# A change to a kernel

A Trainium2 kernel in raw Bass. Each change is traced through the code before it is run; then its result is given, and at the end why.

## The inputs

The reference program's inputs, by name, type and shape:

~~~text
x: float32 [8, 256, 256]
ctx_1024: float32 [8, 256, 256]
g_xattn: float32 [1]
g_ffn: float32 [1]
L0_xattn_Wq: float32 [256, 256]
L0_xattn_Wk: float32 [256, 256]
L0_xattn_Wv: float32 [256, 256]
L0_ffn_Wg: float32 [8, 256]
L0_ffn_W1: float32 [8, 512, 256]
L0_ffn_b1: float32 [8, 512]
L0_ffn_A1: float32 [8, 16, 256]
L0_ffn_B1: float32 [8, 512, 16]
L0_ffn_W2: float32 [8, 256, 512]
L0_ffn_b2: float32 [8, 256]
L0_ffn_A2: float32 [8, 16, 512]
L0_ffn_B2: float32 [8, 256, 16]
L0_ffn_W3: float32 [8, 512, 256]
L0_ffn_b3: float32 [8, 512]
L0_ffn_A3: float32 [8, 16, 256]
L0_ffn_B3: float32 [8, 512, 16]
~~~

## The kernel

This version passes the check below. Parts that the changes do not touch are left out, as marked.

~~~python
from contextlib import ExitStack
import numpy as np
import concourse.bass as bass
from concourse import mybir
F32 = mybir.dt.float32
F32R = mybir.dt.float32r
BF16 = mybir.dt.bfloat16
I32 = mybir.dt.int32
U32 = mybir.dt.uint32
ALU = mybir.AluOpType
ACT = mybir.ActivationFunctionType
AX = mybir.AxisListType.X
P = 128
B, S, D = 8, 256, 256
E, HID, R, K = 8, 512, 16, 2
TOK = B * S
NJ = TOK // P
CH = D // P
HC = HID // P
TPB = S // P
NT_SLOTS = TOK * K // P + E - 1
XBUF = 4
XRING = 3
KJ = K * NJ
JA = NJ - 2 * TPB
JB = NJ - JA
SPARE = JB + 1
NV = JA * K + E * SPARE
NA = NV - E * SPARE - E
KA, KB, KQ = K * JA, K * JB, 8
BRING = 3
# ... lines 32 to 35 left out
GAMMA = 0.96875
KINDS = 3
WCOL = CH * HID
UNITS = 2 * KINDS
UC = WCOL // 2
LCOL = D + HID
# ... lines 42 to 44 left out
BCOL = 2 * HID + D
# ... lines 46 to 48 left out
C_E = C_TILE + NT_SLOTS
# ... lines 50 to 52 left out
def flamingo(nc, x, ctxT, wqkv, tables, mask, gates_in, w_all, lora, biases, wgT, ident_in, consts, out):
    xn2_d = nc.dram_tensor("xn2_rows", (TOK, D + K), F32, kind="Internal").ap()
    out_rows = out.rearrange("b s d -> (b s) d")
# ... lines 56 to 58 left out
    with whole:
        def sb(stack, name, shape, dt=F32):
            return stack.enter_context(nc.sbuf_tensor(name, shape, dt))
        def sem(name):
            return whole.enter_context(nc.semaphore(name))
# ... lines 64 to 72 left out
        tab = sb(early, "tab", [P, 4, S])
        wq = sb(early, "wq", [P, 3, CH, D])
        cx = [sb(early, f"cx{p}", [P, CH, S]) for p in range(2)]
        xs0 = sb(early, "xs0", [P, TPB, D])
        xn = sb(early, "xn", [P, TPB, D])
        xnT = sb(early, "xnT", [P, CH, S])
        v0 = sb(early, "v0", [P, TPB, D])
        tA = sb(early, "tA", [P, 2, S])
        tB = sb(early, "tB", [P, 2, S])
        qT = sb(early, "qT", [P, 2, S])
        kT = sb(early, "kT", [P, 2, S])
# ... lines 84 to 89 left out
        x2 = sb(early, "x2", [P, TPB, D])
        xn2 = sb(early, "xn2", [P, TPB, D])
        xn2T = sb(early, "xn2T", [P, CH, S])
# ... lines 93 to 95 left out
        eps_t = sb(early, "eps_t", [P, 1])
# ... lines 97 to 114 left out
        INB = sb(late, "INB", [P, KB, NV], BF16); ATB = sb(late, "ATB", [P, KB, NV], BF16); PPB = sb(late, "PPB", [P, KB, NV], BF16)
        valB = sb(late, "valB", [P, NV]); viB = sb(late, "viB", [P, NV], I32); gofB = sb(late, "gofB", [P, NV]); nhB = sb(late, "nhB", [P, NV])
        dlB = sb(late, "dlB", [P, JB]); e2B = sb(late, "e2B", [P, JB]); denB = sb(late, "denB", [P, JB])
        waB = sb(late, "waB", [P, JB]); wbB = sb(late, "wbB", [P, JB])
        tiB = sb(late, "tiB", [1, E], I32); tsB = sb(late, "tsB", [1, E], I32); ntB = sb(late, "ntB", [1, E])
        cF9 = sb(late, "cF9", [1, E + 1]); tk9 = sb(late, "tk9", [1, E + 1]); tk = sb(late, "tk", [1, E])
        nb = sb(late, "nb", [1, E]); cB = sb(late, "cB", [1, E]); cBx = sb(late, "cBx", [1, E])
        d1 = sb(late, "d1", [1, E]); dD = sb(late, "dD", [1, E]); dE = sb(late, "dE", [1, E])
        ETB = sb(late, "ETB", [1, NT_SLOTS - NA, E]); PVB = sb(late, "PVB", [1, NT_SLOTS - NA, E])
        efB = sb(late, "efB", [1, NT_SLOTS - NA]); rvB = sb(late, "rvB", [1, NT_SLOTS - NA]); vfB = sb(late, "vfB", [1, NT_SLOTS - NA])
        kjB = sb(late, "kjB", [P, K, JB], BF16); c5B = sb(late, "c5B", [1, E])
        bfB = sb(late, "bfB", [1, NT_SLOTS - NA], I32)
        late.close()
        early.close()
        early.close()
        tiles = ExitStack()
        xg = [sb(tiles, f"xg{q}", [P, D + K]) for q in range(2)]
# ... lines 132 to 138 stand in the diff
        slots = ExitStack()
        INA = sb(slots, "INA", [P, KA, NV], BF16); ATA = sb(slots, "ATA", [P, KA, NV], BF16); PPA = sb(slots, "PPA", [P, KA, NV], BF16)
        BSA = sb(slots, "BSA", [P, KA // KQ, P, KQ], BF16)
        slots.close()
        xh = [sb(tiles, f"xh{p}", [P, D], F32R) for p in range(2)]
        xl = [sb(tiles, f"xl{p}", [P, D], F32R) for p in range(2)]
        xb = [sb(tiles, f"xb{p}", [P, D], BF16) for p in range(2)]
        h1 = sb(tiles, "h1", [P, HID])
        g = sb(tiles, "g", [P, HID])
        gh = sb(tiles, "gh", [P, HID], F32R); gl = sb(tiles, "gl", [P, HID], F32R)
        gb = sb(tiles, "gb", [P, HID], BF16)
        ys = [sb(tiles, f"ys{p}", [P, D]) for p in range(2)]
        first = ExitStack()
        gidxA = sb(first, "gidxA", [P, NV], I32); sidxA = sb(first, "sidxA", [P, NV], U32)
        is1A = sb(first, "is1A", [P, NV]); is0A = sb(first, "is0A", [P, NV])
        valA = sb(first, "valA", [P, NV])
        BB = [sb(first, f"BB{r}", [P, BCOL]) for r in range(BRING)]
        first.close()
        BA = sb(tiles, "BA", [P, E, BCOL])
        tiles.close()
        gidxB, sidxB = cst[:, C_TRI:C_TRI + NV].bitcast(I32), cst[:, C_TRI + NV:C_TRI + 2 * NV].bitcast(U32)
        is1B, is0B = cst[:, C_SEG:C_SEG + NV], cst[:, C_SEG + NV:C_SEG + 2 * NV]
        s_waited = sem("s_waited")
        s_kw, s_ktab, s_vtab, s_tab, s_gin, s_cst = sem("s_kw"), sem("s_ktab"), sem("s_vtab"), sem("s_tab"), sem("s_gin"), sem("s_cst")
        s_xload, s_ctx = [sem(f"s_xload{r}") for r in range(XRING)], [sem(f"s_ctx{p}") for p in range(2)]
        s_stage = [sem(f"s_stage{i}") for i in range(NSTAGE)]
        s_lraw, s_lhi, s_lround = sem("s_lraw"), sem("s_lhi"), sem("s_lround")
# ... lines 166 to 172 stand in the diff
        s_kproj, s_vproj, s_qproj = sem("s_kproj"), sem("s_vproj"), sem("s_qproj")
        s_krot, s_qrot, s_kT, s_qT, s_v = sem("s_krot"), sem("s_qrot"), sem("s_kT"), sem("s_qT"), sem("s_v")
        s_scores, s_ret, s_out, s_x2 = sem("s_scores"), sem("s_ret"), sem("s_out"), sem("s_x2")
        s_mv1, s_sd1, s_nm1, s_xn, s_xnTp, s_xnT = sem("s_mv1"), sem("s_sd1"), sem("s_nm1"), sem("s_xn"), sem("s_xnTp"), sem("s_xnT")
        s_mv2, s_sd2, s_nm2, s_xn2, s_xn2Tp, s_xn2T = (sem("s_mv2"), sem("s_sd2"), sem("s_nm2"), sem("s_xn2"), sem("s_xn2Tp"),
                                                 sem("s_xn2T"))
        s_logit, s_L = sem("s_logit"), sem("s_L")
        s_ln = sem("s_ln")
        s_top, s_two = sem("s_top"), sem("s_two")
        s_r = sem("s_r")
        s_bb, s_ba = [sem(f"s_bb{r}") for r in range(BRING)], [sem(f"s_ba{x}") for x in range(E)]
        s_h1b, s_h3b, s_b2g = sem("s_h1b"), sem("s_h3b"), sem("s_b2g")
        s_fixed, s_grid = sem("s_fixed"), sem("s_grid")
        s_oh, s_H, s_rank, s_slots = sem("s_oh"), sem("s_H"), sem("s_rank"), sem("s_slots")
        s_ind, s_bs, s_hi, s_pp = sem("s_ind"), sem("s_bs"), sem("s_hi"), sem("s_pp")
        s_rows, s_routed, s_eid, s_col = sem("s_rows"), sem("s_routed"), sem("s_eid"), sem("s_col")
        s_e2, s_dl, s_w = sem("s_e2"), sem("s_dl"), sem("s_w")
        s_gates, s_gates_d, s_g0, s_gs = sem("s_gates"), sem("s_gates_d"), sem("s_g0"), sem("s_gs")
        s_xg = [sem(f"s_xg{q}") for q in range(XBUF)]
        s_xT, s_xh, s_xl, s_xb = sem("s_xT"), sem("s_xh"), sem("s_xl"), sem("s_xb")
        s_h1, s_h3, s_silu, s_g = sem("s_h1"), sem("s_h3"), sem("s_silu"), sem("s_g")
        s_gT, s_gh, s_gl, s_gb = sem("s_gT"), sem("s_gh"), sem("s_gl"), sem("s_gb")
        s_y, s_ys = sem("s_y"), sem("s_ys")
        s_scat = [sem(f"s_scat{p}") for p in range(2)]
# ... lines 197 to 203 left out
        def tile_steps(engine, step):
            for i in range(NT_SLOTS):
                step(i, i % XBUF, i == 0, i + 1 < NT_SLOTS)
        def half(s, u):
            return (s - u) // 2
# ... lines 209 to 217 left out
        lA = [(k * LCOL, k * LCOL + (D if k < 2 else HID)) for k in range(KINDS)]
        lB = [(lA[k][1], (k + 1) * LCOL) for k in range(KINDS)]
        spare_w = WH[:, (E - 1) * KINDS * WCOL:E * KINDS * WCOL]
        class carve:
            at = 0
        def spare(n, dt):
            words = -(-n * (2 if dt == BF16 else 4) // 32) * 8
            part = spare_w[:, carve.at:carve.at + words].bitcast(dt)
            carve.at += words
# ... lines 227 to 242 left out
        viA, gofA, nhA = spare(NV, I32), spare(NV, F32), spare(NV, F32)
        kj1 = spare(KJ, BF16)
        junk, junk2 = spare(1, F32), spare(1, F32)
        kjA = spare(KA * NV, BF16).rearrange("p (w v) -> p w v", v=NV)
        slots_x = spare(P * KQ, BF16).rearrange("p (s w) -> p s w", w=KQ)
        w_dst = lambda t, e, m: t[:, bass.ds((e * UNITS + m) * UC, UC)]
        @block.sync
        def _(sp):
            def load_x(t):
                r = t % XRING
                pos_wait(sp, s_x2, t - XRING + 1)
# ... lines 254 to 279 left out
            def load_weights(s, u, kind):
                for m in (2 * kind, 2 * kind + 1):
                    pos_wait(sp, s_wl, s * UNITS + m - NSTAGE + 1)
                    b = (u * UNITS + m) % NSTAGE
# ... lines 284 to 299 left out
            def turn(t, u, more=True, units=True):
                if more:
# ... lines 302 to 304 left out
                if more:
# ... lines 306 to 312 left out
                load_weights(0, 0, kind)
            for t in range(2, B):
                turn(t, t % 2)
            turn(B, 0, more=False)
            def load_biases(i):
                r = i % BRING
                if i == 0:
                    sp.wait_ge(s_eid, 1)
                e = sp.value_load(eid[0:1, i:i + 1], min_val=0, max_val=E - 1)
                if i == 0:
                    sp.wait_ge(s_scores, B)
                elif i == 1:
                    sp.wait_ge(s_out, B)
                    sp.wait_ge(s_xg[0], 16)
# ... lines 327 to 333 stand in the diff
                if i > BRING:
                    sp.wait_ge(s_scat[(i - BRING - 1) % 2], 16 * ((i - BRING - 1) // 2 + 1))
                sp.dma_start(BB[r][:], biases[bass.ds(e, 1), :].to_broadcast([P, BCOL])).then_inc(s_bb[r], 16)
# ... lines 337 to 342 stand in the diff
            for i in range(2, NA):
                load_biases(i)
            for ex in range(E):
                i = NA + ex
                if ex == 0:
                    sp.wait_ge(s_eid, 2)
                    sp.wait_ge(s_routed, 2)
                    sp.wait_ge(s_gates_d, 32)
                if ex == E - TURN:
                    sp.wait_ge(s_h3b, NA)
                    sp.wait_ge(s_b2g, NA)
                sp.wait_ge(s_scat[(i - BRING - 1) % 2], 16 * ((i - BRING - 1) // 2 + 1))
                sp.dma_start(BA[:, (ex + TURN) % E, :], biases[ex:ex + 1, :].to_broadcast([P, BCOL])).then_inc(s_ba[ex], 16)
            sp.wait_ge(s_scat[0], 16 * ((NT_SLOTS + 1) // 2))
            sp.wait_ge(s_scat[1], 16 * (NT_SLOTS // 2))
        @block.tensor
        def _(pe):
# ... lines 360 to 365 left out
            def unit(s, u, m):
                kind, n = m // 2, s * UNITS + m
# ... lines 368 to 375 left out
                else:
                    for h in range(2):
                        c = 2 * (m % 2) + h
                        last = nc.tensor.matmul(pW[m % 2][:, h * D:(h + 1) * D], L[:, c * P:(c + 1) * P], L[:, HID:LCOL],
                                                start=True, stop=True)
                last.then_inc(s_unit, 1)
            def transposes(src, sig, dst=pT):
                for t in range(TPB):
                    for c in range(CH):
                        last = nc.tensor.transpose(dst[:, c * S + t * P:c * S + (t + 1) * P], src[:, t, c * P:(c + 1) * P],
                                                   ident[:])
                last.then_inc(sig, 1)
            def scores(s):
                pe.wait_ge(s_kT, 2 * s)
                pe.wait_ge(s_qT, 2 * s)
                for kb in range(TPB):
                    o, n = kb * S, S - kb * P
                    for m in range(2):
                        last = nc.tensor.matmul(pS[:, o:o + n], kT[:, m, kb * P:(kb + 1) * P], qT[:, m, kb * P:S],
# ... lines 395 to 404 left out
            def attend(s, vv):
                pe.wait_ge(s_ret, s)
                pe.wait_ge(s_v, s)
                pos_wait(pe, s_x2, s - 1)
# ... lines 409 to 412 left out
            def step(s, u, two, three):
# ... lines 414 to 417 left out
                pe.wait_ge(s_ctx[u], 16 * (half(s, u) + 1))
                pos_wait(pe, s_krot, s)
                for m in range(2):
                    for c in range(CH):
                        last = nc.tensor.matmul(pK[:, m * S:(m + 1) * S], wq[:, 1, c, m * P:(m + 1) * P], cx[u][:, c, :],
                                                start=(c == 0), stop=(c == CH - 1))
                last.then_inc(s_kproj, 1)
                if three:
                    pe.wait_ge(s_xn2, s - 1)
                    transposes(xn2, s_xn2Tp)
# ... lines 428 to 447 left out
                for m in range(2):
                    for c in range(CH):
                        last = nc.tensor.matmul(pQ[:, m * S:(m + 1) * S], wq[:, 0, c, m * P:(m + 1) * P], xnT[:, c, :],
# ... lines 451 to 467 left out
            pe.wait_ge(s_xn2, B - 1)
            transposes(xn2, s_xn2Tp)
# ... lines 470 to 472 left out
            for c in range(KA // KQ):
# ... lines 474 to 476 left out
                for w in range(KQ):
                    kj = c * KQ + w
                    nc.tensor.matmul(pK[:, P:P + NV], BSA[:, c, :, w], ATA[:, kj, :], start=(kj == 0), stop=False)
                    last = nc.tensor.matmul(pK[:, P:P + NV], BSA[:, c, :, w], PPA[:, kj, :], start=False, stop=(kj == KA - 1))
# ... lines 481 to 486 left out
            def x_transposes(i, q):
                pe.wait_ge(s_xg[q], 16 * ((i - q) // XBUF + 1))
# ... lines 489 to 495 left out
            def up(dst, i, p, e, kind, sig):
                pos_wait(pe, s_h1b if kind == 0 else s_h3b, i)
                for part, (lhs, W, ready) in enumerate(((xh, WH, s_xh), (xl, WH, s_xl), (xb, WL, s_xb))):
                    if kind == 0:
                        pe.wait_ge(ready, i + 1)
                    for c in range(CH):
                        last = nc.tensor.matmul(dst[:, :], lhs[p][:, c * P:(c + 1) * P],
                                                W[:, bass.ds(e * (UNITS * UC) + (2 * kind + c) * UC, HID)],
# ... lines 504 to 510 left out
            def down(i, e):
                pos_wait(pe, s_ys, i)
                for part, (lhs, W, ready) in enumerate(((gh, WH, s_gh), (gl, WH, s_gl), (gb, WL, s_gb))):
                    pe.wait_ge(ready, i + 1)
                    for c in range(HC):
                        last = nc.tensor.matmul(pY[:, 0:D], lhs[:, c * P:(c + 1) * P],
                                                W[:, bass.ds(e * (UNITS * UC) + 4 * UC + c * D, D)],
                                                start=(part == 0 and c == 0), stop=(part == 2 and c == HC - 1))
                last.then_inc(s_y, 1)
            regs = [pe.alloc_register(f"expert{q}") for q in range(XBUF)]
            def expert(q):
                return pe.snap(regs[q], min_val=0, max_val=E - 1)
            def read_expert(i, q):
                if i in (0, NA):
                    pe.wait_ge(s_eid, 1 if i < NA else 2)
                pe.reg_load(regs[q], eid[0:1, i:i + 1])
            def tile(i, q, first, more):
                p = q % 2
                up(pH1, i, p, expert(q), 0, s_h1)
                if not first:
# ... lines 531 to 536 stand in the diff
                if not first:
                    if i == 1:
                        pe.wait_ge(s_wl, (E - 1) * UNITS)
                    down(i - 1, expert((q - 1) % XBUF))
                if i == 0:
                    unit(E - 1, 1, 2)
                    unit(E - 1, 1, 3)
                if i == 1:
                    unit(E - 1, 1, 4)
                    unit(E - 1, 1, 5)
                    pe.wait_ge(s_xn2, B)
                    transposes(xn2, s_xn2Tp, pO)
                if i == 2:
                    logits(B - 1, pO)
                if i == 4:
                    pe.wait_ge(s_top, 2 * B)
                    ranks(2, pO, trimB[:], onesB[:], HB[:].rearrange("p e j -> p (e j)"), HSB[:].rearrange("p e j -> p (e j)"))
                if i == SAFE - 1:
                    pe.wait_ge(s_wl, E * UNITS)
                if i == 8:
                    pe.wait_ge(s_hi, KA // KQ + 1)
                    pe.wait_ge(s_pp, KA // KQ + 1)
                    pe.wait_ge(s_bs, KA // KQ + 1)
                    for w in range(KB):
                        nc.tensor.matmul(pW[0][:, 0:NV], BSB[:, w, :], ATB[:, w, :], start=(w == 0), stop=False)
                        last_slot = nc.tensor.matmul(pW[0][:, 0:NV], BSB[:, w, :], PPB[:, w, :], start=False, stop=(w == KB - 1))
                    last_slot.then_inc(s_slots, 1)
# ... lines 564 to 570 stand in the diff
            down(NT_SLOTS - 1, expert((NT_SLOTS - 1) % XBUF))
        @block.scalar
        def _(act):
            act.dma_start(gin[:], gates_in).then_inc(s_gin, 16)
            act.wait_ge(s_gin, 16)
            nc.scalar.activation(tg[:], gin[:], ACT.Tanh).then_inc(s_tg, 1)
            act.wait_ge(s_eps, 1)
            def store_factors(part):
                act.wait_ge(s_lhi, 1)
                if part > 0:
                    act.wait_ge(s_lround, part)
                    act.wait_ge(s_lrest[part - 1], KINDS)
                act.dma_start(lora_rows[:, part, :], lpart[part][KEPT * R:E * R, :].bitcast(F32)).then_inc(s_lstore, 16)
            def round_factors():
                act.wait_ge(s_lraw, 16)
                nc.scalar.activation(lpart[0], lraw, ACT.Copy).then_inc(s_lhi, 1)
            def pair_factors():
                for part, cols in ((1, lB), (2, lA)):
                    for a, b in cols:
                        last = nc.scalar.activation(lpart[part][:, a:b], lraw[:, a:b], ACT.Copy)
                    last.then_inc(s_lround, 1)
            def weight_hi(s, u, m):
                act.wait_ge(s_add, s * UNITS + m + 1)
                nc.scalar.activation(w_dst(WH, s, m), stage[(u * UNITS + m) % NSTAGE][:], ACT.Copy).then_inc(s_wh, 1)
            def normal(src, rs, nm, dst, sig):
                for t in range(TPB):
                    last = nc.scalar.activation(dst[:, t, :], src[:, t, :], ACT.Identity, scale=rs[:, t:t + 1],
                                                bias=nm[:, t:t + 1])
                last.then_inc(sig, 1)
            def first_two(b):
                act.wait_ge(s_top, 2 * b + 2)
                nc.scalar.activation(M2[:, b * TPB:(b + 1) * TPB, :], M8[:, :, 0:K], ACT.Copy).then_inc(s_two, 1)
                nc.scalar.activation(idxf[:, :, b * TPB:(b + 1) * TPB], I8[:, :, 0:K].rearrange("p t k -> p k t"), ACT.Copy
                                     ).then_inc(s_two, 1)
            def copy_xn2T(src):
                nc.scalar.activation(xn2T[:].rearrange("p c t -> p (c t)"), src[:, :], ACT.Copy).then_inc(s_xn2T, 1)
            def store_rows(b):
# ... lines 608 to 615 stand in the diff
            def gates(n, wa, wb, j0, j1):
                act.wait_ge(s_w, n + 1)
                for k, w in enumerate((wa, wb)):
                    nc.scalar.activation(gate[:, j0:j1, k], w, ACT.Copy, scale=tg[:, 1:2]).then_inc(s_gates, 1)
                act.wait_ge(s_gates, K * n)
                act.dma_start(xn2_d[j0 * P:j1 * P, D:D + K].rearrange("(j p) k -> p j k", p=P), gate[:, j0:j1, :]
                              ).then_inc(s_gates_d, 16)
            def step(s, u, two, three):
                hi = lambda *ms: [weight_hi(s - 1, 1 - u, m) for m in ms]
                if three:
                    act.wait_ge(s_xn2Tp, s - 1)
                    copy_xn2T(pT)
                act.wait_ge(s_mv1, s + 1)
                nc.scalar.activation(sd1[:], mv1[:, :, 1], ACT.Sqrt, bias=eps_t[:]).then_inc(s_sd1, 1)
                act.wait_ge(s_nm1, s + 1)
# ... lines 631 to 637 left out
                nc.scalar.activation(xnT[:].rearrange("p c t -> p (c t)"), pT[:, :], ACT.Copy).then_inc(s_xnT, 1)
# ... lines 639 to 641 left out
                if s == B - 2:
                    act.wait_ge(s_cst, 16)
                    act.wait_ge(s_lstore, 3 * 16)
                    nc.scalar.activation(trimA, cst[:, C_TRI:C_TRI + P], ACT.Copy, scale=1.0, bias=-1.0).then_inc(s_fixed, 1)
                    nc.scalar.activation(onesA, cst[:, C_TRI:C_TRI + P], ACT.Copy, scale=0.0, bias=1.0).then_inc(s_fixed, 1)
                    nc.scalar.activation(HA, cst[:, C_TRI:C_TRI + P], ACT.Copy, scale=0.0, bias=0.0).then_inc(s_fixed, 1)
                    nc.scalar.activation(F9, cst[:, C_E:C_E + E + 1], ACT.Copy, scale=0.0, bias=0.0).then_inc(s_fixed, 1)
                    nc.scalar.activation(c5, cst[:, C_E:C_E + E], ACT.Copy, scale=float(SPARE), bias=float(SPARE)).then_inc(s_fixed, 1)
                    nc.scalar.activation(kj1, cst[:, C_HI:C_HI + KJ], ACT.Copy, scale=float(P), bias=float(P)).then_inc(s_fixed, 1)
                if s == B - 1:
                    nc.scalar.activation(slots_x, cst[:, C_IOTA:C_IOTA + P].unsqueeze(2).to_broadcast([P, P, KQ]), ACT.Copy
                                         ).then_inc(s_grid, 1)
                if two:
# ... lines 655 to 657 left out
                    if s == B - 1:
# ... lines 659 to 661 left out
                        nc.scalar.activation(denA, e2A, ACT.Copy, scale=1.0, bias=1.0).then_inc(s_e2, 1)
                    act.wait_ge(s_nm2, s)
                    normal(x2, rs2, nm2, xn2, s_xn2)
                act.wait_ge(s_vproj, s + 1)
                nc.scalar.activation(v[u][:].rearrange("p t d -> p (t d)"), pV[:, :], ACT.Copy).then_inc(s_v, 1)
                if two:
                    store_rows(s - 1)
# ... lines 669 to 674 left out
            nc.scalar.activation(kjA.rearrange("p (k j) v -> p k j v", k=K),
                                 kj1.rearrange("p (k j) -> p k j", k=K)[:, :, 0:JA].unsqueeze(3).to_broadcast([P, K, JA, NV]),
                                 ACT.Copy).then_inc(s_grid, 1)
# ... lines 678 to 680 left out
            for c in range(KA // KQ):
                act.wait_ge(s_ind, c + 1)
                nc.scalar.activation(PPA[:, c * KQ:(c + 1) * KQ, :], INA[:, c * KQ:(c + 1) * KQ, :], ACT.Copy, scale=cst[:, C_P:C_P + 1]
                                     ).then_inc(s_pp, 1)
            nc.scalar.activation(junk, eps_t[:], ACT.Sqrt)
            weight_hi(E - 2, 0, 4)
            weight_hi(E - 2, 0, 5)
            first_two(B - 2)
            pX, pH1, pG = bank[0], bank[1], bank[3]
            def x_parts(i, p):
                act.wait_ge(s_xT, i + 1)
                pos_wait(act, s_h3, i - 1)
                nc.scalar.activation(xh[p][:], pX[:, 0:D], ACT.Copy).then_inc(s_xh, 1)
                nc.scalar.activation(xb[p][:], pX[:, 0:D], ACT.Copy).then_inc(s_xb, 1)
            def g_high(i):
                act.wait_ge(s_gT, i + 1)
                pos_wait(act, s_y, i)
                nc.scalar.activation(gh[:], pG[:, :], ACT.Copy).then_inc(s_gh, 1)
            def g_short(i):
                act.wait_ge(s_gh, i + 1)
                nc.scalar.activation(gb[:], gh[:].bitcast(F32), ACT.Copy).then_inc(s_gb, 1)
            def first_gate(i, q, v):
                act.wait_ge(s_xg[q], 16 * ((i - q) // XBUF + 1))
                pos_wait(act, s_gs, i)
                is0 = is0A if i < NA else is0B
                nc.scalar.activation(g0, is0[:, bass.ds(v, 1)], ACT.Copy, scale=xg[q][:, D:D + 1]).then_inc(s_g0, 1)
            def both_gates(i, q, v):
                is1 = is1A if i < NA else is1B
                act.wait_ge(s_g0, i + 1)
# ... lines 710 to 722 stand in the diff
                    x_parts(i + 1, 1 - p)
                first_gate(i, q, v)
                if not first:
                    g_short(i - 1)
# ... lines 727 to 757 stand in the diff
                if i == 3:
                    first_two(B - 1)
                if i == 4:
                    act.wait_ge(s_dl, 2)
# ... lines 762 to 778 stand in the diff
                pool.wait_ge(s_wh, s * UNITS + m + 1)
                nc.gpsimd.tensor_tensor(w_dst(WL, s, m), stage[(u * UNITS + m) % NSTAGE][:], w_dst(WH, s, m).bitcast(F32),
                                        ALU.subtract).then_inc(s_wl, 1)
            def rotated(dst, sig):
                nc.gpsimd.tensor_tensor(dst[:, 0, :], tA[:, 0, :], tB[:, 1, :], ALU.subtract).then_inc(sig, 1)
                nc.gpsimd.tensor_tensor(dst[:, 1, :], tA[:, 1, :], tB[:, 0, :], ALU.add).then_inc(sig, 1)
            nc.gpsimd.memset(eps_t[:], EPS).then_inc(s_eps, 1)
            for lb in range(2):
                nc.gpsimd.memset(LS[lb][:].bitcast(F32), 0.0).then_inc(s_lzero, 1)
            pool.wait_ge(s_lhi, 1)
            for a, b in lB[1:]:
                nc.gpsimd.tensor_tensor(lpart[2][:, a:b], lraw[:, a:b], lpart[0][:, a:b].bitcast(F32), ALU.subtract
                                        ).then_inc(s_lrest[1], 1)
            def step(s, u, two, three):
                pool.wait_ge(s_krot, s + 1)
# ... lines 794 to 804 left out
                if two and s < B - 1:
                    for m in range(4, UNITS):
# ... lines 807 to 809 left out
            def place(i):
                return pool.value_load(vid[0:1, i:i + 1], min_val=0, max_val=NV - 1)
            def one_column(dst, src, i, v):
                nc.gpsimd.tensor_copy(dst[:, i:i + 1], src[:, bass.ds(v, 1)]).then_inc(s_col, 1)
                column[0] += 1
                pool.wait_ge(s_col, column[0])
            def gather(i):
                q = i % XBUF
                if i >= XBUF:
                    pool.wait_ge(s_xT, i - XBUF + 1)
                    pool.wait_ge(s_gs, i - XBUF + 1)
                if i == 0:
                    pool.wait_ge(s_store, 32 * (B - 1))
                    pool.wait_ge(s_gates_d, 16)
                    pool.wait_ge(s_col, 1)
                else:
                    if i == NA:
                        pool.wait_ge(s_eid, 2)
# ... lines 828 to 834 stand in the diff
                                             ).then_inc(s_xg[q], 16)
            def scatter(i):
                p = i % 2
                if i in (0, NA):
# ... lines 839 to 845 stand in the diff
                nc.gpsimd.indirect_dma_start(out=out_rows, out_offset=bass.IndirectOffsetOnAxis(ap=cols[:, i:i + 1], axis=0),
                                             in_=ys[p][:], in_offset=None, bounds_check=TOK - 1,
                                             oob_is_err=False, compute_op=ALU.add).then_inc(s_scat[p], 16)
            pool.wait_ge(s_eid, 1)
            v1 = place(1)
            gather(0)
            gather(1)
            weight_lo(E - 2, 0, 2)
            weight_lo(E - 2, 0, 3)
            gather(2)
            weight_lo(E - 2, 0, 4)
            weight_lo(E - 2, 0, 5)
# ... lines 858 to 868 stand in the diff
            def add(s, u, m):
                n, b = s * UNITS + m, (u * UNITS + m) % NSTAGE
                dve.wait_ge(s_unit, n + 1)
                dve.wait_ge(s_stage[b], 16 * ((n - b) // NSTAGE + 1))
                nc.vector.tensor_tensor(stage[b][:], pW[m % 2][:, :], stage[b][:], ALU.add).then_inc(s_add, 1)
            def rotate(bankt, which, row, sig=None):
                dst = (tA, tB)[row]
                t = tab[:, which + row, :].unsqueeze(1).to_broadcast([P, 2, S])
                last = nc.vector.tensor_tensor(dst[:], bankt[:, :].rearrange("p (m t) -> p m t", m=2), t, ALU.mult)
                if sig is not None:
                    last.then_inc(sig, 1)
            norms = [0]
            def sums(src, st):
                for t in range(TPB):
# ... lines 883 to 891 left out
            def scale(sd, rs):
# ... lines 893 to 904 left out
            shift(mv1, rs1, nm1, s_nm1, scale(sd1, rs1))
# ... lines 906 to 931 left out
            def residual(s, src):
                pos_wait(dve, s_store, 32 * (s - 1))
                dve.wait_ge(s_out, s)
                nc.vector.scalar_tensor_tensor(x2[:].rearrange("p t d -> p (t d)"), pO[:, :], tg[:, 0:1],
                                               src[:, :, :].rearrange("p t d -> p (t d)"), ALU.mult, ALU.add
                                               ).then_inc(s_x2, 1)
# ... lines 938 to 947 left out
            def step(s, u, two, three):
# ... lines 949 to 958 left out
                else:
                    dve.wait_ge(s_sd1, s + 1)
                    dve.wait_ge(s_xn, s)
                    shift(mv1, rs1, nm1, s_nm1, scale(sd1, rs1))
# ... lines 963 to 970 left out
                if two:
# ... lines 972 to 974 left out
                    dve.wait_ge(s_x2, s)
                    n = sums(x2, st2)
# ... lines 977 to 982 left out
                    pos_wait(dve, s_xn2, s - 1)
                    shift(mv2, rs2, nm2, s_nm2, scale(sd2, rs2))
# ... lines 985 to 1013 left out
            R = pK[:, 0:P].rearrange("p (e j) -> p e j", e=E)
# ... lines 1015 to 1034 left out
            for c in range(KA // KQ):
                r = slice(c * KQ, (c + 1) * KQ)
                nc.vector.tensor_tensor(INA[:, r, :],
                                        cst[:, C_IOTA:C_IOTA + NV].unsqueeze(1).to_broadcast([P, KQ, NV]),
                                        vlA[:, r].unsqueeze(2).to_broadcast([P, KQ, NV]), ALU.is_equal).then_inc(s_ind, 1)
# ... lines 1040 to 1043 left out
            tile_row = cst[0:1, C_TILE:C_TILE + NT_SLOTS]
# ... lines 1045 to 1049 left out
            nc.vector.scalar_tensor_tensor(vid[:, 0:NA], efA[0:1], float(SPARE), tile_row[:, 0:NA], ALU.mult, ALU.add).then_inc(s_eid, 1)
# ... lines 1051 to 1061 left out
            dve.wait_ge(s_eid, 1)
            v = dve.value_load(vid[0:1, 0:1], min_val=0, max_val=NV - 1)
            dve.wait_ge(s_slots, KA // KQ)
            row_numbers(viA, gidxA[:], pK[:, P:P + NV])
            dve.wait_ge(s_rows, 1)
            nc.vector.tensor_copy(colg[:, 0:1], gidxA[:, bass.ds(v, 1)]).then_inc(s_col, 1)
            then(nc.vector.tensor_copy(valA[:], pK[:, P:P + NV]))
# ... lines 1069 to 1075 left out
            def late_experts():
                dve.wait_ge(s_wl, E * UNITS)
# ... lines 1078 to 1102 left out
            def late_rows():
                nc.vector.tensor_tensor(INB[:], cst[:, C_IOTA:C_IOTA + NV].unsqueeze(1).to_broadcast([P, KB, NV]),
                                        vlB[:].unsqueeze(2).to_broadcast([P, KB, NV]), ALU.is_equal).then_inc(s_ind, 1)
                dve.wait_ge(s_ind, KA // KQ + 1)
                kjv = kjB[:].rearrange("p k j -> p (k j)").unsqueeze(2).to_broadcast([P, KB, NV])
# ... lines 1108 to 1121 left out
            def late_shifts():
# ... lines 1123 to 1126 left out
                then(nc.vector.tensor_tensor(ETB[:], tile_row[:, 0:NT_SLOTS - NA].unsqueeze(2).to_broadcast([1, NT_SLOTS - NA, E]),
                                             cB[:].unsqueeze(1).to_broadcast([1, NT_SLOTS - NA, E]), ALU.is_ge))
            def late_tiles():
                nc.vector.tensor_tensor(PVB[:, :, 0:E - 1], ETB[:, :, 0:E - 1],
                                        dE[:, 0:E - 1].unsqueeze(1).to_broadcast([1, NT_SLOTS - NA, E - 1]), ALU.mult)
                then(nc.vector.reduce_sum(efB[:], ETB[:], axis=AX))
                then(nc.vector.reduce_sum(rvB[:], PVB[:, :, 0:E - 1], axis=AX))
                then(nc.vector.tensor_scalar(eid[:, NA:NT_SLOTS], efB[:], float(E - 1), None, ALU.min))
                nc.vector.tensor_scalar(bfB[:], eid[:, NA:NT_SLOTS], float(TURN), None, ALU.add)
                then(nc.vector.scalar_tensor_tensor(vfB[:], rvB[:], dD[:, 0:1], tile_row[:, 0:NT_SLOTS - NA], ALU.add, ALU.add))
                nc.vector.tensor_scalar(bid[:, NA:NT_SLOTS], bfB[:], E - 1, None, ALU.bitwise_and)
                nc.vector.tensor_scalar(vid[:, NA:NT_SLOTS], vfB[:], float(NV - 1), None, ALU.min).then_inc(s_eid, 1)
            def late_values():
                dve.wait_ge(s_slots, KA // KQ + 1)
                then(nc.vector.tensor_tensor(valB[:], pW[0][:, 0:NV], valA[:], ALU.add))
# ... lines 1142 to 1173 left out
            def beside_h3(i):
                if i == 0:
                    dve.wait_ge(s_sd2, B)
                    shift(mv2, rs2, nm2, s_nm2, scale(sd2, rs2))
# ... lines 1178 to 1195 left out
            def biased(dst, src, i, x, kind, ready, sig):
                dve.wait_ge(ready, i + 1)
                cols_of = slice(kind * HID, (kind + 1) * HID)
                b = BB[i % BRING][:, cols_of] if i < NA else BA[:, bass.ds(x, 1), cols_of].rearrange("p o h -> p (o h)")
                nc.vector.tensor_tensor(dst[:], src[:, :], b, ALU.add).then_inc(sig, 1)
            def product(i, x):
                biased(g, pH3, i, x, 1, s_h3, s_h3b)
                dve.wait_ge(s_silu, i + 1)
                dve.wait_ge(s_h3b, i + 1)
                nc.vector.tensor_tensor(g[:], g[:], h1[:], ALU.mult).then_inc(s_g, 1)
            def result(i, q):
                p = q % 2
                dve.wait_ge(s_y, i + 1)
                dve.wait_ge(s_b2g, i + 1)
                nc.vector.scalar_tensor_tensor(ys[p][:], pY[:, 0:D], gs[q], ys[p][:], ALU.mult, ALU.add).then_inc(s_ys, 1)
            def tile(i, q, first, more):
                p = q % 2
                x = dve.value_load(bid[0:1, i:i + 1], min_val=0, max_val=E - 1) if i >= NA else 0
                beside_h1(i)
                pos_wait(dve, s_g, i)
                if i < NA:
                    dve.wait_ge(s_bb[i % BRING], 16 * (i // BRING + 1))
                elif i < NA + E:
                    dve.wait_ge(s_ba[i - NA], 16)
                biased(h1, pH1, i, x, 0, s_h1, s_h1b)
                if not first:
                    g_rest(i - 1)
                if more:
                    x_rest(i + 1, 1 - p)
                beside_h3(i)
                product(i, x)
                if not first:
                    result(i - 1, (q - 1) % XBUF)
            dve.wait_ge(s_x2, B)
            variance(st2, mv2, s_mv2, sums(x2, st2))
            x_rest(0, 0)
            tile_steps(dve, tile)
            g_rest(NT_SLOTS - 1)
            result(NT_SLOTS - 1, (NT_SLOTS - 1) % XBUF)
def shape_tables():
    f = np.float32
    base = (np.arange(0, D, 2, dtype=f) + f(0.4 * D)) / f(1.4 * D)
    at = np.arange(S, dtype=f)
    scale = np.power(base[None, :], (at[:, None] / f(512.0))).astype(f)
    freqs = (f(1.0) / np.power(f(10000.0), np.arange(D // 2, dtype=f) / f(D // 2))).astype(f)
    angle = (at[:, None] * freqs[None, :]).astype(f)
    sin, cos = np.sin(angle).astype(f), np.cos(angle).astype(f)
    inv = f(1.0) / scale
    tabs = np.stack([cos * scale, sin * scale, cos * inv, sin * inv], 0)
    tabs = np.ascontiguousarray(tabs.transpose(2, 0, 1)).astype(f)
    u, v = np.arange(S, dtype=f)[None, :], np.arange(P, dtype=f)[:, None]
    first = np.where(u >= v, np.power(f(GAMMA), np.maximum(u - v, 0)), 0).astype(f)
    return tabs, first
def routing_constants():
# ... lines 1250 to 1255 left out
    c[:, C_TILE:C_TILE + NT_SLOTS] = np.arange(NT_SLOTS)[None, :]
# ... lines 1257 to 1260 left out
def kernel(**inputs):
# ... lines 1262 to 1270 left out
    w_all = w_all.reshape(E, KINDS, P, 2, UC).transpose(0, 1, 3, 2, 4).reshape(E, UNITS, P, UC)
# ... lines 1272 to 1274 left out
    arrays = {
        "x": a["x"].reshape(B, TPB, P, D).transpose(0, 2, 1, 3),
        "ctxT": a["ctx_1024"].transpose(0, 2, 1).reshape(B, CH, P, S).transpose(0, 2, 1, 3),
# ... lines 1278 to 1283 left out
        "biases": np.concatenate([f("b1"), f("b3"), f("b2")], 1),
# ... lines 1285 to 1291 left out
    out = nc.dram_tensor("out", (B, S, D), F32, kind="ExternalOutput").ap()
# ... lines 1293 to 1295 left out
~~~

## The check

Each version is built for the chip and then run in the instruction-level simulator with its race detector on. The run must end, and the outputs must be finite and agree with the reference within bounds. A version can fail by a data race, a semaphore race, a deadlock, NaN or inf, wrong values, a read of memory that it has not written, or a refusal by the build. The simulator fills memory that was never written with NaN and refuses most reads of bytes that still belong to an earlier tile.

## Change 1, to the kernel above

~~~diff
--- before.py
+++ after.py
@@ -132,7 +132,7 @@
         gate = sb(tiles, "gate", [P, NJ, K])
         colg = sb(tiles, "colg", [P, NT_SLOTS], U32); cols = sb(tiles, "cols", [P, NT_SLOTS], U32)
         eid = sb(tiles, "eid", [1, NT_SLOTS], I32); vid = sb(tiles, "vid", [1, NT_SLOTS], I32); bid = sb(tiles, "bid", [1, NT_SLOTS], I32)
-        gsel = sb(tiles, "gsel", [P, 1 + XBUF])
+        gsel = sb(tiles, "gsel", [P, 2 + XBUF])
         g0, gs = gsel[:, XBUF:XBUF + 1], [gsel[:, q:q + 1] for q in range(XBUF)]
         base9 = sb(tiles, "base9", [P, E + 1]); one9 = sb(tiles, "one9", [P, E + 1]); HSlast = sb(tiles, "HSlast", [P, E], BF16)
         xg += [sb(tiles, f"xg{q}", [P, D + K]) for q in range(2, XBUF)]
@@ -166,7 +166,7 @@
         s_lstore = sem("s_lstore")
         s_lrest = [sem(f"s_lrest{i}") for i in (1, 2)]
         s_ls = [sem(f"s_ls{i}") for i in range(2)]
-        s_store = sem("s_store")
+        s_store, s_last = sem("s_store"), sem("s_last")
         s_eps, s_tg = sem("s_eps"), sem("s_tg")
         s_idle, s_lzero = sem("s_idle"), sem("s_lzero")
         s_unit, s_add, s_wh, s_wl = sem("s_unit"), sem("s_add"), sem("s_wh"), sem("s_wl")
@@ -327,7 +327,8 @@
                 elif i == 2:
                     sp.wait_ge(s_xg[2], 16)
                     sp.wait_ge(s_x2, B)
-                    sp.wait_ge(s_store, 32 * B)
+                    sp.wait_ge(s_last, 16)
+                    sp.wait_ge(s_xn2, B)
                 else:
                     sp.wait_ge(s_h3b, i - BRING + 1)
                     sp.wait_ge(s_b2g, i - BRING + 1)
@@ -337,6 +338,8 @@
             load_units(E - 1, 1, 0)
             load_factors(E - 1, 1, 1)
             load_biases(0)
+            sp.wait_ge(s_x2, B)
+            sp.dma_start(out_rows[(B - 1) * S:B * S, 0:D].rearrange("(t p) d -> p t d", p=P), x2[:]).then_inc(s_last, 16)
             load_biases(1)
             load_weights(E - 1, 1, 1)
             load_units(E - 1, 1, 2)
@@ -531,6 +534,8 @@
                     g_transposes(i - 1)
                 if more:
                     x_transposes(i + 1, (q + 1) % XBUF)
+                if first:
+                    pe.wait_ge(s_wl, (E - 2) * UNITS + 4)
                 up(pH3, i, p, expert(q), 1, s_h3)
                 if more:
                     read_expert(i + 1, (q + 1) % XBUF)
@@ -564,7 +569,7 @@
             read_expert(0, 0)
             x_transposes(0, 0)
             keep_clock(4, WL, pS)
-            pe.wait_ge(s_wl, (E - 2) * UNITS + 4)
+            pe.wait_ge(s_wl, (E - 2) * UNITS + 2)
             pe.wait_ge(s_top, 2 * (B - 1))
             tile_steps(pe, tile)
             g_transposes(NT_SLOTS - 1)
@@ -608,8 +613,9 @@
                 rows = bass.ds(b * S, S)
                 act.wait_ge(s_x2, b + 1)
                 act.wait_ge(s_xn2, b + 1)
-                for rows_d, buf in ((out_rows, x2), (xn2_d, xn2)):
-                    act.dma_start(rows_d[rows, 0:D].rearrange("(t p) d -> p t d", p=P), buf[:]).then_inc(s_store, 16)
+                if b < B - 1:
+                    act.dma_start(out_rows[rows, 0:D].rearrange("(t p) d -> p t d", p=P), x2[:]).then_inc(s_store, 16)
+                act.dma_start(xn2_d[rows, 0:D].rearrange("(t p) d -> p t d", p=P), xn2[:]).then_inc(s_store, 16)
             def deviation(b):
                 act.wait_ge(s_mv2, b + 1)
                 nc.scalar.activation(sd2[:], mv2[:, :, 1], ACT.Sqrt, bias=eps_t[:]).then_inc(s_sd2, 1)
@@ -710,13 +716,32 @@
                 pos_wait(act, s_ys, i - XBUF + 1)
                 nc.scalar.activation(gs[q], is1[:, bass.ds(v, 1)], ACT.Identity, scale=xg[q][:, D + 1:D + 2], bias=g0
                                      ).then_inc(s_gs, 1)
-            def tile(i, q, first, more):
-                p = q % 2
+            places = [None, None]
+            def read_places(i):
                 if i == 0:
                     act.wait_ge(s_routed, 1)
                 if i == NA:
                     act.wait_ge(s_routed, 2)
-                v = act.value_load(vid[0:1, i:i + 1], min_val=0, max_val=NV - 1)
+                    act.wait_ge(s_eid, 2)
+                places[0] = act.value_load(vid[0:1, i:i + 1], min_val=0, max_val=NV - 1)
+                if i > NA:
+                    places[1] = act.value_load(bid[0:1, i - 1:i], min_val=0, max_val=E - 1)
+            def scaled_bias(i, q, at):
+                p = q % 2
+                act.wait_ge(s_gs, i + 1)
+                if i < NA:
+                    act.wait_ge(s_bb[i % BRING], 16 * (i // BRING + 1))
+                    b2 = BB[i % BRING][:, 2 * HID:BCOL]
+                else:
+                    if i < NA + E:
+                        act.wait_ge(s_ba[i - NA], 16)
+                    b2 = BA[:, bass.ds(at, 1), 2 * HID:BCOL].rearrange("p o d -> p (o d)")
+                if i >= 2:
+                    act.wait_ge(s_scat[p], 16 * half(i, p))
+                nc.scalar.activation(ys[p][:], b2, ACT.Copy, scale=gs[q]).then_inc(s_b2g, 1)
+            def tile(i, q, first, more):
+                p = q % 2
+                v, at = places
                 if not first:
                     g_high(i - 1)
                 if more:
@@ -727,31 +752,20 @@
                 if i == 2:
                     act.wait_ge(s_xn2Tp, B)
                     copy_xn2T(pO)
-                if i == 0:
-                    weight_hi(E - 1, 1, 0)
-                    weight_hi(E - 1, 1, 1)
                 act.wait_ge(s_h1b, i + 1)
                 nc.scalar.activation(h1[:], h1[:], ACT.Silu).then_inc(s_silu, 1)
                 both_gates(i, q, v)
-                act.wait_ge(s_gs, i + 1)
-                if i < NA:
-                    act.wait_ge(s_bb[i % BRING], 16 * (i // BRING + 1))
-                    b2 = BB[i % BRING][:, 2 * HID:BCOL]
-                else:
-                    if i < NA + E:
-                        act.wait_ge(s_ba[i - NA], 16)
-                    x = act.value_load(bid[0:1, i:i + 1], min_val=0, max_val=E - 1)
-                    b2 = BA[:, bass.ds(x, 1), 2 * HID:BCOL].rearrange("p o d -> p (o d)")
-                if i >= 2:
-                    act.wait_ge(s_scat[p], 16 * half(i, p))
-                nc.scalar.activation(ys[p][:], b2, ACT.Copy, scale=gs[q]).then_inc(s_b2g, 1)
+                if not first:
+                    scaled_bias(i - 1, (q - 1) % XBUF, at)
                 if i == 0:
                     act.wait_ge(s_nm2, B)
                     normal(x2, rs2, nm2, xn2, s_xn2)
-                    store_rows(B - 1)
+                    weight_hi(E - 1, 1, 0)
+                    weight_hi(E - 1, 1, 1)
                 if i == 1:
                     weight_hi(E - 1, 1, 2)
                     weight_hi(E - 1, 1, 3)
+                    store_rows(B - 1)
                 if i == 2:
                     weight_hi(E - 1, 1, 4)
                     weight_hi(E - 1, 1, 5)
@@ -762,17 +776,23 @@
                     nc.scalar.activation(e2B[:], dlB[:], ACT.Exp).then_inc(s_e2, 1)
                     act.wait_ge(s_e2, 3)
                     nc.scalar.activation(denB[:], e2B[:], ACT.Copy, scale=1.0, bias=1.0).then_inc(s_e2, 1)
+                    nc.scalar.activation(gsel[:, 1 + XBUF:2 + XBUF], eps_t[:], ACT.Silu)
                 if i == 6:
                     gates(2, waB[:], wbB[:], JA, NJ)
                 if i == 7:
                     act.wait_ge(s_ind, KA // KQ + 1)
                     nc.scalar.activation(PPB[:], INB[:], ACT.Copy, scale=cst[:, C_P:C_P + 1]).then_inc(s_pp, 1)
+                if more:
+                    read_places(i + 1)
             x_parts(0, 0)
             deviation(B - 1)
             nc.scalar.activation(junk2, eps_t[:], ACT.Silu)
+            read_places(0)
             tile_steps(act, tile)
+            last_at = act.value_load(bid[0:1, NT_SLOTS - 1:NT_SLOTS], min_val=0, max_val=E - 1)
             g_high(NT_SLOTS - 1)
             g_short(NT_SLOTS - 1)
+            scaled_bias(NT_SLOTS - 1, (NT_SLOTS - 1) % XBUF, last_at)
         @block.gpsimd
         def _(pool):
             def weight_lo(s, u, m):
@@ -828,7 +848,7 @@
                         pool.wait_ge(s_rows, 2)
                     one_column(colg, gidxA if i < NA else gidxB, i, v1 if i == 1 else place(i))
                 if i == NA:
-                    pool.wait_ge(s_store, 32 * B)
+                    pool.wait_ge(s_store, 32 * B - 16)
                     pool.wait_ge(s_gates_d, 32)
                 nc.gpsimd.indirect_dma_start(out=xg[q][:], out_offset=None, in_=xn2_d[0:JA * P, :] if i < NA else xn2_d,
                                              in_offset=bass.IndirectOffsetOnAxis(ap=colg[:, i:i + 1], axis=0)
@@ -839,7 +859,8 @@
                     pool.wait_ge(s_routed, 1 if i < NA else 2)
                 one_column(cols, sidxA if i < NA else sidxB, i, place(i))
                 if i == 0:
-                    pool.wait_ge(s_store, 32 * B)
+                    pool.wait_ge(s_store, 32 * (B - 1))
+                    pool.wait_ge(s_last, 16)
                 else:
                     pool.wait_ge(s_scat[1 - p], 16 * ((i + p) // 2))
                 pool.wait_ge(s_ys, i + 1)
@@ -858,11 +879,11 @@
             for i in range(NT_SLOTS):
                 if i + XBUF - 1 < NT_SLOTS:
                     gather(i + XBUF - 1)
-                if i >= 1:
-                    scatter(i - 1)
                 if i < 3:
                     weight_lo(E - 1, 1, 2 * i)
                     weight_lo(E - 1, 1, 2 * i + 1)
+                if i >= 1:
+                    scatter(i - 1)
             scatter(NT_SLOTS - 1)
         @block.vector
         def _(dve):
~~~

### Trace

1. Hunks, in order.
   - `gsel` grows from 5 to 6 columns.
   - `s_last` is new.
   - `load_biases(2)` waits `s_last` 16 and `s_xn2` B in place of `s_store` 32*B.
   - The sync queue stores the last `x2` between `load_biases(0)` and `load_biases(1)`.
   - TensorE waits `s_wl` 38 before the tiles, and 40 inside tile 0 before `up(pH3...)`.
   - `store_rows(7)` stores only `xn2`.
   - ScalarE reads places one tile ahead, runs `scaled_bias` one tile late, moves `weight_hi(E-1,1,0/1)` and `store_rows(B-1)` later, and adds a Silu into gsel column 5.
   - Pool's `s_store` waits become 240 and 224 plus `s_last`, and `weight_lo` moves ahead of `scatter`.

2. Constants: NJ=16, JA=12, JB=4, SPARE=5, NV=64, NA=16, NT_SLOTS=39, XBUF=4. `gsel` goes from 20 to 24 bytes a partition. `g0` is column 4 and `gs` are columns 0 to 3, so column 5 belongs to no one else.

3. `s_store` totals: batches 0 to 6 give 32 each, 224 in all; batch 7 gives 16, so 240 = 32*8-16. No printed wait now asks for more than 240. Can batch 7's increments fill the 224 wait early? `store_rows(7)` waits `s_x2` 8, and `residual(8)` first does `pos_wait(dve, s_store, 32 * (s - 1))`, which is 224. The earlier stores had therefore all landed before batch 7 could add.

4. Output rows in DRAM. Scatter 0 accumulates into `out_rows`, and the Trainium skill's DMA page says an accumulate needs the earlier DMA's semaphore. It waits `s_store` 224 (batches 0 to 6, both stores) and `s_last` 16 (batch 7). Every base row has landed, and later scatters chain on `s_scat`.

5. Is `x2` complete when the sync queue reads it? `sp.wait_ge(s_x2, B)` stands directly before the DMA. Can that wait block something `residual(8)` needs? VectorE waits `s_x2` B before its tiles, while units 2 and up of expert 7 are made by TensorE inside the tiles. `residual(8)` therefore cannot need sync loads behind this point. `load_biases(1)` already waited `s_out` B and a gather.

6. Overwriting `x2`: `BB[2]` waits `s_last` (DMA read done) and `s_xn2` 8 (the read by `normal` done). What of `xn2`, whose store is no longer waited there? TensorE transposes `xn2` in its tile 1, and the old `load_biases(2)` had no wait on that, so in a race-free old version `BB[2]` could not cover `xn2`.
   `BA` is larger and may. Its first load waits scatter 12 (`s_scat[0]` 112). Pool runs `gather(16)` before `scatter(12)` in iteration 13, and `gather(16)` waits `s_store` 240. The `xn2` store precedes any `BA` write.

7. DRAM `xn2_d`: gathers below NA read `xn2_d[0:JA * P, :]`, rows 0 to 1535, and batch 7 writes rows 1792 to 2047. Gathers from 16 on wait 240 and `s_gates_d` 32.

8. TensorE weights. `up` kind 0 reads units 0 and 1 of an expert (UC=512), and 36+2=38 covers expert 6. Kind 1 reads units 2 and 3, covered by 40. `down(0)` waits 42. Does the weaker wait expose bank[1] to an older reader? The first matmul of `up(pH1)` waits `s_xh` 1. ScalarE issues that after `weight_hi(E - 2, 0, 5)`, which waits `s_add` 42, stronger than the adds behind the old 40. Pool reaches `weight_lo(E - 2, 0, 3)` after `gather(1)`, which needs no tile of TensorE, so the new wait in tile 0 ends.

9. ScalarE tile 0: `x_parts(1)`, `first_gate(0)`, Silu, gates, then `s_nm2` 8, `normal`, `weight_hi` 42 and 43. `beside_h3(0)` opens with the shift that raises `s_nm2`, before `product(0)`. The old ScalarE took adds 43 and 44 before Silu, so those adds do not hang on Silu. Could an add in `beside_h1(0)` need a stage freed by the delayed units? The bodies of `beside_h1` and the value of NSTAGE are left out; no printed line makes this cycle.

10. Pool iterations: at i=0 `gather(3)`, then `weight_lo` 0 and 1; at i=1 `gather(4)` (`s_xT` 1, `s_gs` 1), then `weight_lo` 2 and 3 needing `s_wh` 45 and 46. Those come at the end of ScalarE tile 1, after `scaled_bias(0)`, which has no `s_scat` wait. At i=2, `s_wh` 48 follows `scaled_bias(1)`, also without one. Only `scaled_bias(2)` in tile 3 waits scatter 0, and Pool issues that in iteration 1. No cycle.

11. Delayed `scaled_bias`. Tile 1: VectorE runs `product(1)`, then `result(0)` waiting `s_b2g` 1; ScalarE gives Silu 1 first, then `scaled_bias(0)`. Middle, tile 17: `scaled_bias(16)` waits `s_ba[0]` and `s_scat[0]` 128, that is scatters 0 to 14. Scatter 14 needs `result(14)` from VectorE tile 15. Last: after the loop `scaled_bias(38)` gives `s_b2g` 39, which the final `result` awaits.

12. Reuse under that delay. `gs[q]` is rewritten by `both_gates(i)` only after `s_ys` i-3, so after `result(i-4)`, which itself waited for `scaled_bias(i-4)`. `BB` is reloaded at i after `s_b2g` i-2, the count of `scaled_bias(i-3)`. For `load_biases(3)` that is 1, met in ScalarE tile 1. At ex = E-TURN the sync queue waits `s_b2g` 16, met in tile 16, which needs only `s_ba[0]`.

13. Indices: `read_places(17)` loads `vid[17]` and `bid[16]`, and tile 17 uses them for tile 17's gates and the bias of 16. Tile 16 has `at` None, but `scaled_bias(15)` takes the BB branch. `read_places(16)` waits `s_routed` 2 and `s_eid` 2; `bid` is written before the `vid` instruction carrying that increment, on a strict FIFO engine. `last_at` reads `bid[38]`. Two loaded values are live together; how registers are given out is not printed.

14. The new Silu reads `eps_t` in tile 4. `BB` ends below `xn2` by step 6, and `eps_t` is allocated after it. `BA` loads wait scatter 12, which follows ScalarE work of much later tiles. The junk areas in expert 7's weights are avoided, since column 5 of `gsel` is the target. Input and output are legal SBUF operands.

15. Weighing: no printed line yields a fault. The riskiest new access is the `xn2` store that `load_biases(2)` and scatter 0 no longer wait for; `pool.wait_ge(s_store, 32 * B - 16)` in `gather(NA)`, ahead of `scatter(12)`, closes it against `BA`. What remains is a deadlock through the unseen `beside_h1`. The forecast is a pass.

Verdict before the run: it passes the check (chance of passing: 82 in 100).

### Result

The version passed the check. It also gave the right result on a Trainium2 chip.

## Why change 1 passed

A near version failed with a data race:

~~~text
RaceCondition: Single-core race (core 0)
WRITE(BB2) without proper synchronization with prior op READ(x2) which is DVE instruction #286, but this WRITE is only synchronized with DVE instructions through #285. The current op is SDMA packets on HWDGE queue of SP (qSPDynamicHW) engines 0,1,2,3,4,5,6,7,8,9,10,11,12,13,14,15 (#131 on engine 0).
Prior Instruction I-11056 : DVE BNStats wait:S[s_x2]>=8 out=[dt.float32@st2_set:[[12, 128], [1, 6]]] in=[dt.float32@x2_set:[[512, 128], [1, 256]]] 
[cut]
~~~

From that version to this one:

~~~diff
--- before.py
+++ after.py
@@ -133,5 +133,5 @@
         colg = sb(tiles, "colg", [P, NT_SLOTS], U32); cols = sb(tiles, "cols", [P, NT_SLOTS], U32)
         eid = sb(tiles, "eid", [1, NT_SLOTS], I32); vid = sb(tiles, "vid", [1, NT_SLOTS], I32); bid = sb(tiles, "bid", [1, NT_SLOTS], I32)
-        gsel = sb(tiles, "gsel", [P, 1 + XBUF])
+        gsel = sb(tiles, "gsel", [P, 2 + XBUF])
         g0, gs = gsel[:, XBUF:XBUF + 1], [gsel[:, q:q + 1] for q in range(XBUF)]
         base9 = sb(tiles, "base9", [P, E + 1]); one9 = sb(tiles, "one9", [P, E + 1]); HSlast = sb(tiles, "HSlast", [P, E], BF16)
@@ -329,4 +329,5 @@
                     sp.wait_ge(s_x2, B)
                     sp.wait_ge(s_last, 16)
+                    sp.wait_ge(s_xn2, B)
                 else:
                     sp.wait_ge(s_h3b, i - BRING + 1)
@@ -758,9 +759,9 @@
                     scaled_bias(i - 1, (q - 1) % XBUF, at)
                 if i == 0:
+                    act.wait_ge(s_nm2, B)
+                    normal(x2, rs2, nm2, xn2, s_xn2)
                     weight_hi(E - 1, 1, 0)
                     weight_hi(E - 1, 1, 1)
                 if i == 1:
-                    act.wait_ge(s_nm2, B)
-                    normal(x2, rs2, nm2, xn2, s_xn2)
                     weight_hi(E - 1, 1, 2)
                     weight_hi(E - 1, 1, 3)
@@ -776,5 +777,5 @@
                     act.wait_ge(s_e2, 3)
                     nc.scalar.activation(denB[:], e2B[:], ACT.Copy, scale=1.0, bias=1.0).then_inc(s_e2, 1)
-                    nc.scalar.activation(g0, eps_t[:], ACT.Silu)
+                    nc.scalar.activation(gsel[:, 1 + XBUF:2 + XBUF], eps_t[:], ACT.Silu)
                 if i == 6:
                     gates(2, waB[:], wbB[:], JA, NJ)
~~~

`BB[2]` reuses bytes of `x2`, and `x2` has three last readers to clear: VectorE's `sums(x2, st2)`, ScalarE's `normal(x2, rs2, nm2, xn2, s_xn2)` and the new output store. In `load_biases(2)`, `sp.wait_ge(s_last, 16)` covers only the store, and `sp.wait_ge(s_x2, B)` covers only VectorE up to `residual`'s write.

The near version lacked `sp.wait_ge(s_xn2, B)`. Its message names the pair: the `BB2` DMA write against the `BNStats` read of `x2`, VectorE instruction #286, with synchronization only through #285. That read itself waits `s_x2` 8, so the same count cannot prove that it has ended.

`s_xn2` 8 does. The statistics feed `variance`, which raises `s_mv2`; `deviation` waits on that and raises `s_sd2`; VectorE's shift raises `s_nm2`; `normal` waits `s_nm2` 8 and raises `s_xn2`. The added wait therefore follows both compute readers.

In the kernel before the change, `sp.wait_ge(s_store, 32 * B)` gave the same protection, because `store_rows` waits `s_xn2` before either store. The deciding rule comes from the code and the message: a semaphore orders only work its increments follow. The near version on a chip: not run.

The trace in hindsight. The forecast was right. Step 6 decided it by asking whether `BB[2]` may overwrite `x2` and citing `s_xn2` 8. Its account is incomplete: it lists the store and "the read by `normal`" but omits VectorE's statistics read, the one the near version raced with. The same wait closes that read through `s_mv2`, `s_sd2` and `s_nm2`.

Step 15 ranked the `xn2` store as riskiest; the near failure lay in `x2`.

Steps 9 and 15 left a possible deadlock through the unseen `beside_h1`; the pass settles that for this version, as it does the register doubt in step 13. Step 6's inference that `BB[2]` misses `xn2` rests on the earlier version being race-free, not on printed addresses.

To carry over. When a wait on a store is replaced before a buffer's bytes are reused, list every reader of the old buffer on each engine and check that a remaining wait follows each one. A semaphore that releases a reader does not show that the reader has finished.
